# A change to a kernel

A Trainium2 kernel in raw Bass. Each change is traced through the code before it is run; then its result is given, and at the end why.

## The inputs

From the reference program:

~~~python
kernel_name = 'mk_gnn_ffn_d1_gnn_r32_9c66ad'
~~~

The reference program's inputs, by name, type and shape:

~~~text
x: float32 [3125, 256]
src: int32 [53125]
dst: int32 [53125]
L0_gnn_gcn_W: float32 [256, 256]
L0_gnn_gcn_b: float32 [256]
L0_gnn_lin_W: float32 [256, 256]
L0_gnn_lin_b: float32 [256]
L0_gnn_gate_W: float32 [256, 256]
L0_gnn_gate_b: float32 [256]
L0_gnn_bn_gamma: float32 [256]
L0_gnn_bn_beta: float32 [256]
L0_ffn_Wr: float32 [256, 8]
L0_ffn_br: float32 [8]
L0_ffn_ln_g: float32 [8, 256]
L0_ffn_ln_b: float32 [8, 256]
L0_ffn_W1: float32 [8, 256, 1024]
L0_ffn_b1: float32 [8, 1024]
L0_ffn_W2: float32 [8, 1024, 256]
L0_ffn_b2: float32 [8, 256]
~~~

## The kernel

This version passes the check below. Parts that the changes do not touch are left out, as marked.

~~~python
from contextlib import ExitStack
import concourse.bass as bass
from concourse import mybir
P = 128
F32, F16, I32 = mybir.dt.float32, mybir.dt.float16, mybir.dt.int32
ALU = mybir.AluOpType
ACT = mybir.ActivationFunctionType
AX = mybir.AxisListType.X
EPS = 1e-5
WINDOW = 64
SLOTS = 13
BASES = 8
OH = 6
SLOT_ROWS = 256
U = 2
LOW = 64
XN_SCALE = 1024.0
EXPONENT = 0x7F800000
def build_gnn_moe(nc, x, src, dst, gcn_W, gcn_b, lin_W, lin_b, gate_W, gate_b, bn_gamma, bn_beta,
                  Wr, br, ln_g, ln_b, W1, b1, W2, b2, out):
    N, D = x.shape
    E, _, H = W1.shape
    EDGES = src.shape[0]
    NT = -(-N // P)
    NPAD = NT * P
    KD, KH = D // P, H // P
    LAST = N - (NT - 1) * P
    BODY = 2 * SLOTS
    ET = BODY * 2 * E
    ROWS = ET // 4
    FULL = EDGES // (4 * P)
    TAIL = EDGES - FULL * 4 * P
    XG = (NT - 1) // 4
    CH = 400
    NCH = NPAD // CH
    ST = (2 * N + E * (SLOT_ROWS - 1)) // SLOT_ROWS
    SC = ST * SLOT_ROWS // P
    NB = ST // U
    HIGH = NPAD // LOW
    DUMP = 2 * NPAD
    EW = E * KD * H
# ... lines 42 to 45 left out
    CB = CG + E * KD
    CV = CB + E * KD
    PROWS = CV + 5 * KD
    t_dram = nc.dram_tensor("message_table", (NPAD, 2 * D), F16, kind="Internal").ap()
    xnT_dram = nc.dram_tensor("xnT_table", (P, KD, NPAD), F32, kind="Internal").ap()
    dinv_dram = nc.dram_tensor("dinv_row", (NT, P), F32, kind="Internal").ap()
    xn_dram = nc.dram_tensor("token_table", (NPAD, 2 * D), F16, kind="Internal").ap()
    y_dram = nc.dram_tensor("expert_rows", (DUMP + SC * P, D), F32, kind="Internal").ap()
    with ExitStack() as ctx:
        def sb(name, shape, dt):
            return ctx.enter_context(nc.sbuf_tensor(name, shape, dt))
        def sem(name):
            return ctx.enter_context(nc.semaphore(name))
        WALL = sb("WALL", [P, 4 * EW], F16)
# ... lines 60 to 63 left out
        mask_lo = WALL[:, 0:LOW * ET].rearrange("p (k t) -> p k t", t=ET)
        mask_hi = WALL[:, LOW * ET:(LOW + HIGH) * ET].rearrange("p (k t) -> p k t", t=ET)
        brow = WALL[0:1, 3 * EW:3 * EW + 2 * H].bitcast(F32)
        A = sb("A", [P, KD * NPAD], F32)
        B = sb("B", [P, KD * NPAD], F32)
        R = sb("R", [P, SLOTS * D], F32)
        S = sb("S", [P, KD * H], F32)
        AT = A[:].rearrange("p (k n) -> p k n", k=KD)
        BT = B[:].rearrange("p (k n) -> p k n", k=KD)
        BR = B[:].rearrange("p (t d) -> p t d", d=D)
        RS = R[:].rearrange("p (s d) -> p s d", d=D)
# ... lines 75 to 87 left out
        lo16 = R[:, 3 * ET:3 * ET + ET // 2].bitcast(F16)
        hi16 = R[:, 3 * ET + ET // 2:4 * ET].bitcast(F16)
        XN = [RS[:, 7, :], RS[:, 8, :]]
        XS = [RS[:, 9, :], RS[:, 10, :]]
        TS = [RS[:, 11, :], RS[:, 12, :]]
        TH = [RS[:, 0, :].bitcast(F16), RS[:, 1, :].bitcast(F16)]
# ... lines 94 to 96 left out
        DX = S[:, KD * D:KD * D + KD * CH].rearrange("p (k n) -> p k n", k=KD)
# ... lines 98 to 101 left out
        iota = sb("iota", [P, P], F32)
# ... lines 103 to 115 left out
        wp2 = small[:, 6:7]
# ... lines 117 to 120 left out
        iota_p = small[:, 24:25]
        zsc, zinv = small[:, 27:28], small[:, 28:29]
# ... lines 123 to 127 left out
        svx = A[:, 22 * P:22 * P + 6 * NT].rearrange("p (t v) -> p t v", v=6)
# ... lines 129 to 132 left out
        HN = [RS[:, 0, :], RS[:, 1, :]]
        V = [RS[:, 2, :], RS[:, 3, :]]
        VT = [RS[:, 4, :], RS[:, 5, :]]
        XH = [RS[:, 6, :].bitcast(F16), RS[:, 7, :].bitcast(F16)]
        WrS = RS[:, 8, 0:KD * E].rearrange("p (k e) -> p k e", k=KD)
        brS = RS[:, 8, 16:16 + E]
        NE = NT * E
        def rt(i):
            return A[:, i * 256:i * 256 + NE].rearrange("p (t e) -> p t e", e=E)
        tri = A[:, 20 * 256:20 * 256 + P]
        valid = A[:, 21 * 256:21 * 256 + NT]
        far = A[:, 21 * 256 + 32:21 * 256 + 32 + NT]
        iota16 = A[:, 22 * 256:22 * 256 + P // 2].bitcast(F16)
        LO = [A[:, 22 * 256 + 64 + 64 * i:22 * 256 + 128 + 64 * i].bitcast(F16) for i in range(2)]
        V2 = [A[:, 23 * 256 + 64 * (1 + i):23 * 256 + 64 * (2 + i)].bitcast(F16)
              .rearrange("p (v t) -> p v t", v=2) for i in range(2)]
        wts = route[:, 0:2 * NT].rearrange("p (k t) -> p k t", k=2)
        gidx = route[:, 2 * NT:2 * NT + SC].bitcast(I32)
        sidx = route[:, 2 * NT + SC:2 * NT + 2 * SC].bitcast(I32)
        exp_i = route[:, 2 * NT + 2 * SC:2 * NT + 2 * SC + ST].bitcast(I32)
        g0 = 2 * NT + 2 * SC + ST
        gi = route[:, g0:g0 + 4].bitcast(I32)
        si = route[:, g0 + 4:g0 + 8].bitcast(I32)
        XT16 = [A[:, 512 * i:512 * (i + 1)].bitcast(F16).rearrange("p (v k t) -> p v k t", v=2, k=KD) for i in range(2)]
        HF = A[:, 1024:3072]
        HHI = A[:, 3072:4096].bitcast(F16)
        HLO = A[:, 4096:5120].bitcast(F16)
        XGr = [RS[:, i, :].bitcast(F16) for i in range(4)]
        Y = [RS[:, 4 + i, :] for i in range(4)]
        FIN = [A[:, 2048 * i:2048 * (i + 1)].rearrange("p (t k d) -> p t k d", t=4, k=2) for i in range(2)]
        def ps(name, shape, dt=F32):
            return ctx.enter_context(nc.psum_tensor(name, shape, dt))
        PH = ps("ph", [P, 2048])
        Q = [PH[:, 512 * i:512 * (i + 1)] for i in range(4)]
        G = [PH[:, 0:1024].rearrange("p (m n) -> p m n", m=KD), PH[:, 1024:2048].rearrange("p (m n) -> p m n", m=KD)]
        PA = [ps("pa0", [P, 512]), ps("pa1", [P, 512])]
        PB = ps("pb", [P, 512])
        P16 = ps("p16", [P, 1024], F16)
        MS = [PA[0], PA[1], Q[1], Q[2]]
        s_const0, s_const, s_pads = sem("const0"), sem("const"), sem("pads")
        s_edges, s_xlast, s_par, s_gcnw, s_linw = (sem(n) for n in ("edges", "xlast", "par", "gcnw", "linw"))
        s_x = [sem(f"xin{i}") for i in range(4)]
# ... lines 175 to 177 left out
        s_edges_done, s_masks, s_hist, s_degsq, s_dinv = (
            sem(n) for n in ("edges_done", "masks", "hist", "degsq", "dinv"))
        s_par_T, s_params, s_mean, s_sq = (sem(n) for n in ("par_T", "params", "mean", "sq"))
# ... lines 181 to 204 left out
        s_xh_st = [sem(f"xh_st{i}") for i in range(2)]
        s_tri, s_sh, s_exp, s_msum, s_cnt, s_onehots, s_perm, s_routed = (
            sem(n) for n in ("tri", "sh", "exp", "msum", "cnt", "onehots", "perm", "routed"))
        s_b2 = sem("b2")
        s_xg = [sem(f"xg{i}") for i in range(4)]
        s_sc = [sem(f"sc{i}") for i in range(4)]
        s_gcopy, s_xgT, s_xt, s_h1, s_gelu, s_hs, s_y, s_yr = (
            sem(n) for n in ("gcopy", "xgT", "xt", "h1", "gelu", "hs", "y", "yr"))
        s_yload = [sem(f"yload{i}") for i in range(2)]
        s_fin0, s_fin, s_out = sem("fin0"), sem("fin"), sem("out")
        block = ctx.enter_context(nc.Block())
        ds = bass.ds
        @block.sync
        def _(sp):
            sp.wait_ge(s_pads, 3)
# ... lines 220 to 223 left out
            for i in range(4):
                sp.dma_start(BR[:, i * XG:(i + 1) * XG, :],
                             x[i * XG * P:(i + 1) * XG * P, :].rearrange("(t p) d -> p t d", p=P)).then_inc(s_x[i], 16)
            sp.dma_start(BR[0:LAST, NT - 1, :], x[(NT - 1) * P:N, :]).then_inc(s_xlast, 16)
            sp.dma_start(gcnW, gcn_W.rearrange("(k p) n -> p k n", p=P)).then_inc(s_gcnw, 16)
            sp.dma_start(linWv, lin_W.rearrange("(k p) n -> p k n", p=P)).then_inc(s_linw, 16)
            def store_tile(t, i):
                sp.wait_ge(s_xTc, t + 1)
                sp.dma_start(xnT_dram[:, :, ds(t * P, P)], XS[i].rearrange("p (k n) -> p k n", k=KD)).then_inc(s_xs_st[i], 16)
                sp.wait_ge(s_tlo, t + 1)
                sp.dma_start(t_dram[ds(t * P, P), :], TH[i]).then_inc(s_t_st[i], 16)
# ... lines 235 to 256 left out
            for c in range(NCH // 2):
                sp.dma_start(R[:, 2 * c * CH:2 * (c + 1) * CH],
                             dinv_dram.rearrange("t p -> (t p)")[2 * c * CH:2 * (c + 1) * CH].rearrange("(a n) -> a n", a=1)
                             .to_broadcast([P, 2 * CH])).then_inc(s_dbc[c], 16)
            sp.wait_ge(s_h, NCH)
            sp.wait_ge(s_xpad2, 1)
            for i in range(4):
                sp.dma_start(BR[:, i * XG:(i + 1) * XG, :],
                             x[i * XG * P:(i + 1) * XG * P, :].rearrange("(t p) d -> p t d", p=P)).then_inc(s_xr[i], 16)
            sp.dma_start(BR[0:LAST, NT - 1, :], x[(NT - 1) * P:N, :]).then_inc(s_xr[4], 16)
            sp.dma_start(WrS, Wr.rearrange("(k p) e -> p k e", p=P)).then_inc(s_wr, 16)
            sp.dma_start(brS, br.rearrange("(a e) -> a e", a=1).to_broadcast([P, E])).then_inc(s_wr, 16)
            sp.dma_start(S[:], b2.rearrange("(a e) d -> a (e d)", a=1).to_broadcast([P, E * D])).then_inc(s_b2, 16)
            def store_token(t, i):
                sp.wait_ge(s_xlo, t + 1)
                sp.dma_start(xn_dram[ds(t * P, P), :], XH[i]).then_inc(s_xh_st[i], 16)
            with sp.Fori(0, NT // 2) as g:
                for i in range(2):
                    store_token(g * 2 + i, i)
            store_token(NT - 1, 0)
            for i in range(4):
                sp.wait_ge(s_sc[i], 16 * NB)
            def load_y(g, i):
                sp.dma_start(FIN[i], y_dram[ds(g * 8 * P, 8 * P), :].rearrange("(t p k) d -> p t k d", p=P, k=2)
                             ).then_inc(s_yload[i], 16)
            def store_out(g):
                sp.wait_ge(s_fin, g * 4 + 4)
                sp.dma_start(out[ds(g * 4 * P, 4 * P), :].rearrange("(t p) d -> p t d", p=P),
                             BR[:, ds(g * 4, 4), :]).then_inc(s_out, 16)
            load_y(0, 0)
            load_y(1, 1)
            for g in range(NT // 4 - 2):
                store_out(g)
                load_y(g + 2, g % 2)
            store_out(NT // 4 - 2)
            sp.dma_start(FIN[0][0:LAST, 0, :, :], y_dram[(NT - 1) * 2 * P:(NT - 1) * 2 * P + 2 * LAST, :]
                         .rearrange("(p k) d -> p k d", k=2)).then_inc(s_yload[0], 16)
            store_out(NT // 4 - 1)
            sp.wait_ge(s_fin, NT)
            sp.dma_start(out[(NT - 1) * P:N, :], BR[0:LAST, NT - 1, :]).then_inc(s_out, 16)
            sp.wait_ge(s_out, 16 * (NT // 4 + 1))
            for i in range(2):
                sp.wait_ge(s_t_st[i], 16)
        @block.gpsimd
        def _(pool):
            pool.memset(edge_d, N).then_inc(s_pads, 1)
            pool.memset(edge_s, N).then_inc(s_pads, 1)
            pool.memset(BR[:, NT - 1, :], 0.0).then_inc(s_pads, 1)
            pool.memset(ident[:], 0.0).then_inc(s_const0, 1)
            pool.memset(ones[:], 1.0).then_inc(s_const, 1)
# ... lines 307 to 313 left out
            pool.wait_ge(s_const0, 1)
            pool.affine_select(out=ident[:], in_=ident[:], compare_op=ALU.not_equal, fill=1.0, base=0,
                               pattern=[[-1, P]], channel_multiplier=1).then_inc(s_const, 1)
            pool.wait_ge(s_edges_done, 1)
            for half in range(2):
                a, b = half * ET // 2, (half + 1) * ET // 2
                for j in range(HIGH):
                    last = pool.tensor_scalar(mask_hi[:, j, a:b], hi16[:, a:b], float(j), None, ALU.is_equal)
                last.then_inc(s_hi_masks, 1)
            pool.wait_ge(s_t_st[0], 16 * (NT - NT // 2))
            pool.wait_ge(s_t_st[1], 16 * (NT // 2))
            pool.wait_ge(s_edges_done, 1)
            pool.wait_ge(s_tT, NT)
# ... lines 327 to 329 left out
            def gather_body(n0, c0, round0):
                for r in range(2):
                    pool.tensor_copy(idx_ring[:, r * SLOTS:(r + 1) * SLOTS],
                                     src_i[:, ds(c0 + r * SLOTS, SLOTS)]).then_inc(s_idx, 1)
                    pool.wait_ge(s_idx, round0 + (r + 1))
                    for j in range(SLOTS):
                        pool.wait_ge(s_msg, n0 + (r * SLOTS + j + 1))
                        pool.sem_inc(s_hold, 1)
                        pool.indirect_dma_start(
                            out=RS[:, j, :].bitcast(F16), out_offset=None, in_=t_dram[:, :],
                            in_offset=bass.IndirectOffsetOnAxis(ap=idx_ring[:, r * SLOTS + j:r * SLOTS + j + 1], axis=0),
                        ).then_inc(s_slot[j], 16)
# ... lines 342 to 349 left out
            def dx(c):
                pool.wait_ge(s_tanh, c + 1)
                pool.wait_ge(s_dxg, c + 1)
                pool.tensor_tensor(DX, AT[:, :, ds(c * CH, CH)], BT[:, :, ds(c * CH, CH)], ALU.subtract).then_inc(s_dx, 1)
# ... lines 354 to 356 left out
            pool.wait_ge(s_h, NCH)
            pool.memset(BR[:, NT - 1, :], 0.0).then_inc(s_xpad2, 1)
            pool.wait_ge(s_hn, NT)
            pool.affine_select(out=tri, in_=ones[:], compare_op=ALU.is_gt, fill=0.0, base=0,
# ... lines 361 to 368 left out
            pool.wait_ge(s_routed, 1)
            pool.wait_ge(s_xh_st[0], 16 * (NT - NT // 2))
            pool.wait_ge(s_xh_st[1], 16 * (NT // 2))
            def gather_x(n, i, count, first):
                if not first:
                    pool.wait_ge(s_xgT, n - 1)
                pool.tensor_copy(gi[:, 2 * i:2 * i + 2], gidx[:, ds(n * 2, 2)]).then_inc(s_gcopy, 1)
                pool.wait_ge(s_gcopy, count)
                pool.sem_inc(s_hold, 1)
                for h in range(2):
                    j = 2 * i + h
                    pool.indirect_dma_start(out=XGr[j], out_offset=None, in_=xn_dram[:, :],
                                            in_offset=bass.IndirectOffsetOnAxis(ap=gi[:, j:j + 1], axis=0)
                                            ).then_inc(s_xg[j], 16)
# ... lines 383 to 395 left out
            def turn(b, first, gathers):
                for i in range(U):
                    n = b * U + i
                    if i < gathers:
                        gather_x(n + 3, 1 - i, n * 2 + 4, False)
                        scatter_y(n, b, i, n * 2 + 5, first)
                    else:
                        scatter_y(n, b, i, n + ST + 1, first)
# ... lines 404 to 411 left out
        def _(act):
# ... lines 413 to 416 left out
            for v, n in rows:
                act.dma_start(prow[r0:r0 + n, :], v).then_inc(s_par, 16)
                r0 += n
            act.wait_ge(s_mean, 1)
            act.activation(nst[:, 3, :], nst[:, 2, :], ACT.Sqrt, bias=epst, scale=1.0 / D).then_inc(s_sq, 1)
            act.wait_ge(s_hist, 1)
# ... lines 423 to 429 left out
            def copy_xT(t, i, first):
                act.wait_ge(s_xT, t + 1)
                if not first:
                    act.wait_ge(s_xs_st[i], (t - i) * 8)
                    act.wait_ge(s_xw, t - 1)
                act.activation(XS[i], Q[i][:, 0:D], ACT.Copy).then_inc(s_xTc, 1)
            def messages(t, i, first):
                act.wait_ge(s_xw, t + 1)
                if not first:
                    act.wait_ge(s_tT, t - 1)
                    act.wait_ge(s_tlo, t - 1)
                act.activation(TS[i], PA[i][:, 0:D], ACT.Copy, scale=nst[:, 5, ds(t, 1)]).then_inc(s_ts, 1)
                if not first:
                    act.wait_ge(s_t_st[i], (t - i) * 8)
                act.wait_ge(s_ts, t + 1)
                act.activation(TH[i][:, 0:D], TS[i], ACT.Copy).then_inc(s_thi, 1)
# ... lines 446 to 475 left out
            def tanh(c):
                act.wait_ge(s_zs, c + 1)
                for m in range(KD):
                    last = act.activation(AT[:, m, ds(c * CH, CH)], AT[:, m, ds(c * CH, CH)], ACT.Tanh,
                                          bias=params[:, CV + m:CV + m + 1], scale=zinv)
                last.then_inc(s_tanh, 1)
# ... lines 482 to 493 left out
            def norm_tile(t, i, first):
                if not first:
                    act.wait_ge(s_hT, t - 1)
                for m in range(KD):
                    last = act.activation(HN[i][:, m * P:(m + 1) * P], AT[:, m, ds(t * P, P)], ACT.Identity,
                                          bias=bbi[:, m:m + 1], scale=bsc[:, m:m + 1])
                last.then_inc(s_hn, 1)
# ... lines 501 to 510 left out
            def token(t, i, first):
                act.wait_ge(s_vT, t + 1)
                if not first:
                    act.wait_ge(s_log, t - 1)
                act.activation(VT[i], PA[i][:, 0:D], ACT.Copy).then_inc(s_vTc, 1)
                if not first:
                    act.wait_ge(s_xh_st[i], (t - i) * 8)
                act.activation(XH[i][:, 0:D], V[i], ACT.Copy).then_inc(s_xhi, 1)
            for i in range(2):
# ... lines 520 to 547 left out
        def _(pe):
# ... lines 549 to 562 left out
            pe.transpose(PB[:, 0:PROWS], prow[0:PROWS, :], ident[0:PROWS, 0:PROWS]).then_inc(s_par_T, 1)
            pe.wait_ge(s_gmax, 1)
            pe.transpose(PA[0][0:1, 0:P], wam, ident[:]).then_inc(s_gmax_pe, 1)
            pe.wait_ge(s_gmax, 2)
            pe.matmul(PA[1][:, 0:1], ones[0:1, :], wamr[0:1, :], start=True, stop=True).then_inc(s_gmax_pe, 1)
            for half in range(2):
                pe.wait_ge(s_masks, (half + 1) * (LOW // 8))
                pe.wait_ge(s_hi_masks, half + 1)
                if half == 0:
                    pe.wait_ge(s_edges_done, 1)
                for t in range(half * ET // 2, (half + 1) * ET // 2):
                    mm = pe.matmul(Q[0][0:LOW, 0:HIGH], mask_lo[:, :, t], mask_hi[:, :, t],
                                   start=(t == 0), stop=(t == ET - 1))
            mm.then_inc(s_hist, 1)
            pe.wait_ge(s_gcnw, 16)
            def x_T(t, i, first):
                pe.wait_ge(s_xn, t + 1)
                if not first:
                    pe.wait_ge(s_xTc, t - 1)
                for k in range(KD):
                    last = pe.transpose(Q[i][:, k * P:(k + 1) * P], XN[i][:, k * P:(k + 1) * P], ident[:])
                last.then_inc(s_xT, 1)
            def times_gcn(t, i, first):
                pe.wait_ge(s_xTc, t + 1)
                if not first:
                    pe.wait_ge(s_ts, t - 1)
                for k in range(KD):
                    last = pe.matmul(PA[i][:, 0:D], XS[i][:, k * P:(k + 1) * P], gcnW[:, k, :],
                                     start=(k == 0), stop=(k == KD - 1))
                last.then_inc(s_xw, 1)
            def t_T(t, i, first):
                pe.wait_ge(s_ts, t + 1)
                if not first:
                    pe.wait_ge(s_z0, t - 1)
                for k in range(KD):
                    last = pe.transpose(Q[2 + i][:, k * P:(k + 1) * P], TS[i][:, k * P:(k + 1) * P], ident[:])
                last.then_inc(s_tT, 1)
# ... lines 600 to 622 left out
            def sums(n0, round0, step=None):
                for k in range(BODY):
# ... lines 625 to 628 left out
                    pe.wait_ge(s_oh, n0 + (k + 1))
                    pe.wait_ge(s_zadd, n0 + (k + (3 if k < BODY % 4 else 1)))
                    for m in range(KD):
                        for v in range(2):
# ... lines 633 to 640 left out
            def top(u):
                pe.wait_ge(s_w_am, u + 1)
                pe.transpose(PB[0:1, 128:256], wam, ident[:]).then_inc(s_w_amT, 1)
            def spread(u):
                pe.wait_ge(s_w_amr, u + 1)
                pe.matmul(PB[:, 256:257], ones[0:1, :], wamr[0:1, :], start=True, stop=True).then_inc(s_w_bc, 1)
# ... lines 647 to 676 left out
                def step(k):
                    if k == 9:
                        top(e + E)
                    if k == 12:
                        spread(e + E)
# ... lines 682 to 688 left out
            def gate(c, i, first):
                pe.wait_ge(s_tanh, c + 1)
                if not first:
                    pe.wait_ge(s_dxg, c)
                for m in range(KD):
                    for k in range(KD):
                        last = pe.matmul(G[i][:, m, 0:CH], gateW[:, k, m * P:(m + 1) * P],
                                         AT[:, k, ds(c * CH, CH)], start=(k == 0), stop=(k == KD - 1))
                last.then_inc(s_gate, 1)
# ... lines 698 to 702 left out
            def rows_of(t, i, first):
                pe.wait_ge(s_hn, t + 1)
                if not first:
                    pe.wait_ge(s_x2, t - 1)
                for k in range(KD):
                    last = pe.transpose(PA[i][:, k * P:(k + 1) * P], HN[i][:, k * P:(k + 1) * P], ident[:])
                last.then_inc(s_hT, 1)
# ... lines 710 to 716 left out
            def v_T(t, i, first):
                pe.wait_ge(s_v, t + 1)
                if not first:
                    pe.wait_ge(s_vTc, t - 1)
                for k in range(KD):
                    last = pe.transpose(PA[i][:, k * P:(k + 1) * P], V[i][:, k * P:(k + 1) * P], ident[:])
                last.then_inc(s_vT, 1)
            def router(t, i):
                pe.wait_ge(s_vTc, t + 1)
                for k in range(KD):
                    last = pe.matmul(PB[:, ds(t * E, E)], VT[i][:, k * P:(k + 1) * P], WrS[:, k, :],
                                     start=(k == 0), stop=(k == KD - 1))
                last.then_inc(s_log, 1)
# ... lines 730 to 739 left out
            router(NT - 2, 1)
            router(NT - 1, 0)
            pe.wait_ge(s_msum, 1)
            pe.wait_ge(s_tri, 4)
            pe.matmul(Q[0][:, 0:NE], tri, rt(6).rearrange("p t e -> p (t e)"), start=True, stop=True)
            pe.matmul(Q[1][:, 0:NE], ones[:], rt(6).rearrange("p t e -> p (t e)"), start=True, stop=True).then_inc(s_cnt, 1)
            def place(g, first, last):
                for i in range(2):
                    pe.wait_ge(s_onehots, g * 2 + i + 1)
                    mm = pe.matmul(Q[2][:, 0:2 * SC], LO[i], V2[i].rearrange("p v t -> p (v t)"),
                                   start=first and i == 0, stop=last and i == 1)
                    mm.then_inc(s_perm, 1)
            place(0, True, False)
            with pe.Fori(1, NT - 1) as g:
                place(g, False, False)
            place(NT - 1, False, True)
            pe.wait_ge(s_routed, 1)
            def tokens_T(n, b, i, first):
                for h in range(2):
                    pe.wait_ge(s_xg[2 * i + h], (b + 1) * 16)
                if not first:
                    pe.wait_ge(s_xt, n)
                for h in range(2):
                    for q in range(4):
                        last = pe.transpose(P16[:, q * SLOT_ROWS + h * P:q * SLOT_ROWS + (h + 1) * P],
                                            XGr[2 * i + h][:, q * P:(q + 1) * P], ident16[:])
                last.then_inc(s_xgT, 1)
# ... lines 767 to 780 left out
            def down(n, e, first):
                if not first:
                    pe.wait_ge(s_yr, n * 2)
                for half in range(2):
                    pe.wait_ge(s_hs, n * 4 + 2 * (half + 1))
                    for c in range(half * KH // 2, (half + 1) * KH // 2):
                        for hv, w in ((HHI, W2hi), (HHI, W2lo), (HLO, W2hi)):
# ... lines 788 to 793 left out
            def expert(n):
                return pe.value_load(exp_i[0:1, ds(n, 1)], min_val=0, max_val=E - 1)
            def turn(b, first, last):
                before = None if first else expert(b * U - 1)
                es = [expert(b * U + i) for i in range(U)]
                for i in range(U):
                    n = b * U + i
                    if not (last and i == U - 1):
                        tokens_T(n + 1, b if i < U - 1 else b + 1, 1 - i, False)
                    up(n, es[i], i, first and i == 0)
                    if i or not first:
                        down(n - 1, es[i - 1] if i else before, first)
# ... lines 806 to 812 left out
        def _(dve):
            made = [0]
            def link(ins):
                made[0] += 1
                ins.then_inc(s_dve, 1)
                dve.wait_ge(s_dve, made[0])
# ... lines 819 to 831 left out
            def tiles_of(v):
                return v.rearrange("p (q c) -> p q c", c=4)
            def rows4(q):
                return q[:, 0:ET].rearrange("p (c q) -> p q c", c=4)
# ... lines 836 to 855 left out
            dve.tensor_copy(ident16[:], ident[:])
            def combine(sv):
                m_e, q_e, m_o, q_o = (sv[:, :, v:v + 1].rearrange("p t a -> p (t a)") for v in (1, 2, 4, 5))
                dve.tensor_tensor(nst[:, 0, :], m_e, m_o, ALU.add)
                dve.tensor_tensor(nst[:, 2, :], q_e, q_o, ALU.add)
                link(dve.tensor_tensor(nst[:, 1, :], m_e, m_o, ALU.subtract))
                link(dve.tensor_tensor(nst[:, 1, :], nst[:, 1, :], nst[:, 1, :], ALU.mult))
                dve.tensor_scalar(nst[:, 0, :], nst[:, 0, :], 0.5, None, ALU.mult)
                return dve.scalar_tensor_tensor(out=nst[:, 2, :], in0=nst[:, 1, :], scalar=D / 4.0, in1=nst[:, 2, :],
                                                op0=ALU.mult, op1=ALU.add)
            for i in range(4):
                dve.wait_ge(s_x[i], 16)
                with dve.Fori(i * XG, (i + 1) * XG) as t:
                    dve.bn_stats(svx[:, ds(t, 1), :].rearrange("p a v -> p (a v)"),
                                 BR[:, ds(t, 1), :].rearrange("p a d -> p (a d)"))
            dve.wait_ge(s_xlast, 16)
            link(dve.bn_stats(svx[:, NT - 1, :], BR[:, NT - 1, :]))
            combine(svx).then_inc(s_mean, 1)
            for half in range(2):
                a, b = half * ET // 2, (half + 1) * ET // 2
                with dve.Fori(0, LOW // 8) as g:
                    for j in range(8):
                        last = dve.tensor_scalar(mask_lo[:, ds(g * 8 + j, 1), a:b].rearrange("p a t -> p (a t)"),
                                                 lo16[:, a:b], iota[:, ds(g * 8 + j, 1)], None, ALU.is_equal)
                    last.then_inc(s_masks, 1)
                if half == 0:
                    dve.wait_ge(s_gcnw, 16)
                    dve.tensor_reduce(wam, S[:, 0:KD * D], AX, ALU.max, apply_absolute_value=True).then_inc(s_gmax, 1)
                    dve.wait_ge(s_gmax_pe, 1)
                    dve.tensor_reduce(wamr[0:1, :], PA[0][0:1, 0:P], AX, ALU.max).then_inc(s_gmax, 1)
            dve.wait_ge(s_gmax_pe, 2)
            link(dve.tensor_scalar(wmax, PA[1][:, 0:1], 1e-30, None, ALU.max))
            link(dve.tensor_scalar(wp2.bitcast(I32), wmax.bitcast(I32), EXPONENT, None, ALU.bitwise_and))
            link(dve.reciprocal(zsc, wp2))
            dve.tensor_scalar(zinv, wp2, 2.0 ** 15 / (2 * D) and (2 * D) / 2.0 ** 15, None, ALU.mult)
            link(dve.tensor_scalar(zsc, zsc, 2.0 ** 15 / (2 * D), None, ALU.mult))
            dve.wait_ge(s_sq, 1)
            dve.reciprocal(nst[:, 6, :], nst[:, 3, :]).then_inc(s_sq, 1)
            dve.wait_ge(s_degsq, 1)
            link(dve.reciprocal(dinv[:], nst[:, 4, :]))
            dve.tensor_scalar(nst[:, 5, :], dinv[:], zsc, None, ALU.mult).then_inc(s_dinv, 1)
            dve.wait_ge(s_sq, 2)
            def xn_tile(t, i, first):
                if not first:
                    dve.wait_ge(s_xT, t - 1)
                dve.tensor_scalar(XN[i], BR[:, ds(t, 1), :].rearrange("p a d -> p (a d)"), nst[:, 0, ds(t, 1)],
                                  nst[:, 6, ds(t, 1)], ALU.subtract, ALU.mult).then_inc(s_xn, 1)
            def t_low(t, i, first):
                dve.wait_ge(s_thi, t + 1)
                dve.tensor_tensor(TH[i][:, D:2 * D], TS[i], TH[i][:, 0:D], ALU.subtract).then_inc(s_tlo, 1)
            def z0_tile(t, i):
                dve.wait_ge(s_tT, t + 1)
                dve.tensor_copy(AT[:, :, ds(t * P, P)],
                                Q[2 + i][:, 0:D].rearrange("p (k n) -> p k n", k=KD)).then_inc(s_z0, 1)
# ... lines 910 to 927 left out
            def onehot(n0, c0, k):
                dve.wait_ge(s_msg, n0 + (SLOTS - OH + 1 + k))
                dve.tensor_scalar(oh[:, k % OH, :], iota_w[:], dst_rel[:, ds(c0 + k, 1)], None, ALU.is_equal).then_inc(s_oh, 1)
            def add(n0, base, k):
                dve.wait_ge(s_msg, n0 + (SLOTS + k + 1))
                dve.wait_ge(s_zadd, n0 + (k + 4))
                z = AT[:, :, ds(base, WINDOW)]
                dve.tensor_tensor(z, z, MS[k % 4][:, 0:KD * WINDOW].rearrange("p (m w) -> p m w", m=KD),
                                  ALU.add).then_inc(s_zadd, 1)
# ... lines 937 to 951 left out
            def row_max(u):
                dve.wait_ge(s_w_amT, u + 1)
                dve.tensor_reduce(wamr[0:1, :], PB[0:1, 128:256], AX, ALU.max).then_inc(s_w_amr, 1)
            def scale(u):
                dve.wait_ge(s_w_bc, u + 1)
                dve.tensor_scalar(wmax, PB[:, 256:257], 1e-30, None, ALU.max).then_inc(s_w_sc0, 1)
                dve.wait_ge(s_w_sc0, u * 3 + 1)
                dve.tensor_scalar(wp2.bitcast(I32), wmax.bitcast(I32), EXPONENT, None, ALU.bitwise_and).then_inc(s_w_sc0, 1)
                dve.wait_ge(s_w_sc0, u * 3 + 2)
                dve.reciprocal(wmax, wp2).then_inc(s_w_sc0, 1)
                dve.wait_ge(s_w_sc0, u * 3 + 3)
            def low_part(u, dest, hi):
                dve.wait_ge(s_w_hi, u + 1)
                dve.scalar_tensor_tensor(out=dest, in0=S[:], scalar=wsc, in1=hi, op0=ALU.mult,
                                         op1=ALU.subtract).then_inc(s_w_lo, 1)
# ... lines 967 to 1016 left out
            with dve.If(npass > 1):
                with dve.Fori(1, npass) as w:
                    dve.wait_ge(s_zadd, w * ET + 4)
                    dve.tensor_scalar(iota_w[:], iota_w[:], float(WINDOW), None, ALU.add).then_inc(s_passb, 1)
                    dve.tensor_scalar(base_i[:, :, 0:BODY], base_i[:, :, 0:BODY], float(WINDOW), float(NPAD - WINDOW), ALU.add,
                                      ALU.min).then_inc(s_passb, 1)
# ... lines 1023 to 1035 left out
            def mix(c, i):
                h = AT[:, :, ds(c * CH, CH)]
                dve.wait_ge(s_sig, c + 1)
                dve.wait_ge(s_dx, c + 1)
                dve.tensor_tensor(h, DX, G[i][:, :, 0:CH],
                                  ALU.mult).then_inc(s_dxg, 1)
                dve.wait_ge(s_dxg, c + 2)
                dve.tensor_tensor(h, h, BT[:, :, ds(c * CH, CH)], ALU.add).then_inc(s_mix, 1)
                dve.wait_ge(s_mix, c + 1)
                dve.tensor_scalar(h, h, 0.0, None, ALU.max).then_inc(s_h, 1)
                dve.wait_ge(s_h, c + 1)
            def node_stats(c, n):
                for m in range(KD):
                    last = dve.bn_stats(bsv[:, m, ds(c, 1), :].rearrange("p a v -> p (a v)"), AT[:, m, ds(c * CH, n)])
                return last
# ... lines 1051 to 1066 left out
            def x2_tile(t, i):
                v = BR[:, ds(t, 1), :].rearrange("p a d -> p (a d)")
                dve.wait_ge(s_hT, t + 1)
                dve.tensor_tensor(v, v, PA[i][:, 0:D], ALU.add).then_inc(s_x2, 1)
                dve.wait_ge(s_x2, t + 1)
                return dve.bn_stats(svh[:, ds(t, 1), :].rearrange("p a v -> p (a v)"), v)
# ... lines 1073 to 1078 left out
            link(x2_tile(NT - 1, 0))
            combine(svh).then_inc(s_var, 1)
            dve.wait_ge(s_sq1, 1)
            link(dve.reciprocal(nst[:, 6, :], nst[:, 3, :]))
# ... lines 1083 to 1088 left out
            def token(t, i, first):
                if not first:
                    dve.wait_ge(s_vT, t - 1)
                    dve.wait_ge(s_xlo, t - 1)
                dve.tensor_scalar(V[i], BR[:, ds(t, 1), :].rearrange("p a d -> p (a d)"), nst[:, 0, ds(t, 1)],
                                  nst[:, 7, ds(t, 1)], ALU.subtract, ALU.mult).then_inc(s_v, 1)
            def token_low(t, i):
                dve.wait_ge(s_xhi, t + 1)
                dve.tensor_tensor(XH[i][:, D:2 * D], V[i], XH[i][:, 0:D], ALU.subtract).then_inc(s_xlo, 1)
# ... lines 1098 to 1108 left out
            def bc_e(v):
                return v.rearrange("p (t a) -> p t a", a=1).to_broadcast([P, NT, E])
            def bc_t(v, n=E):
                return v.rearrange("p (a e) -> p a e", a=1).to_broadcast([P, NT, n])
# ... lines 1113 to 1115 left out
            TOT, INC, SL, TMP = rt(7), rt(8), rt(9), rt(10)
# ... lines 1117 to 1128 left out
            def choose(one, best, index):
                link(dve.tensor_reduce(best, PR, AX, ALU.max))
                link(dve.tensor_tensor(EQ, PR, bc_e(best), ALU.is_equal))
                link(dve.scalar_tensor_tensor(out=EQ, in0=EQ, scalar=-float(E), in1=bc_t(iota[:, E:2 * E]),
                                              op0=ALU.mult, op1=ALU.add))
                link(dve.tensor_reduce(index, EQ, AX, ALU.min))
                link(dve.tensor_tensor(one, bc_t(iota[:, 0:E]), bc_e(index), ALU.is_equal))
# ... lines 1136 to 1174 left out
                link(dve.tensor_copy(posi.rearrange("p (t k) -> p t k", k=2)[:, :, k:k + 1],
                                     pos.rearrange("p (t a) -> p t a", a=1)))
            link(dve.tensor_scalar(pi2, posi, P - 1, None, ALU.bitwise_and))
            link(dve.tensor_copy(lane, pi2))
            link(dve.tensor_scalar(pi2, posi, P.bit_length() - 1, None, ALU.arith_shift_right))
            link(dve.tensor_copy(tile_of, pi2))
            def onehots(g, first):
                for i in range(2):
                    n = g * 2 + i
                    if not first:
                        dve.wait_ge(s_perm, n - 1)
                    dve.tensor_scalar(LO[i], iota16, lane[:, ds(n, 1)], None, ALU.is_equal)
                    dve.tensor_scalar(V2[i][:, 0, :], iota16[:, 0:SC], tile_of[:, ds(n, 1)], iota[:, ds(n + 1, 1)],
                                      ALU.is_equal, ALU.mult)
                    dve.tensor_scalar(V2[i][:, 1, :], iota16[:, 0:SC], tile_of[:, ds(n, 1)], iota_p,
                                      ALU.is_equal, ALU.mult).then_inc(s_onehots, 1)
            onehots(0, True)
            with dve.Fori(1, NT) as g:
                onehots(g, False)
            ef = rt(15).rearrange("p t e -> p (t e)")[:, 0:ST]
            link(dve.tensor_scalar(ef, iota[:, 0:ST], tend[:, 0:1], None, ALU.is_ge))
            for e in range(1, E):
                link(dve.scalar_tensor_tensor(out=ef, in0=iota[:, 0:ST], scalar=tend[:, e:e + 1], in1=ef,
                                              op0=ALU.is_ge, op1=ALU.add))
            dve.tensor_scalar(exp_i, ef, float(E - 1), None, ALU.min)
            dve.wait_ge(s_perm, 2 * NT)
            v1, lane_s = Q[2][:, 0:SC], Q[2][:, SC:2 * SC]
            sf = [rt(16 + a).rearrange("p t e -> p (t e)")[:, 0:SC] for a in range(4)]
            slot_id = A[:, 21 * 256 + 64:21 * 256 + 64 + SC]
            filled, vi, vh, tok = sf
            link(dve.tensor_scalar(filled, v1, 0.0, None, ALU.is_gt))
            link(dve.tensor_scalar(vi.bitcast(I32), v1, -1.0, 0.0, ALU.add, ALU.max))
# ... lines 1207 to 1219 left out
            def expert(n):
                return dve.value_load(exp_i[0:1, ds(n, 1)], min_val=0, max_val=E - 1)
            def result(n, e, b, i, first):
                for h in range(2):
                    j = 2 * i + h
                    if h == 0:
                        dve.wait_ge(s_y, n * 2 + 2)
                    if not first:
                        dve.wait_ge(s_sc[j], b * 16)
                    dve.scalar_tensor_tensor(out=Y[j], in0=PA[h][:, 0:D], scalar=sc2[:, ds(e, 1)],
                                             in1=b2bc[:, ds(e, 1), :].rearrange("p a d -> p (a d)"),
                                             op0=ALU.mult, op1=ALU.add).then_inc(s_yr, 1)
            def split(n, e, half, first):
                c0, c1 = half * KH // 2 * SLOT_ROWS, (half + 1) * KH // 2 * SLOT_ROWS
                dve.wait_ge(s_gelu, n * KH + (half + 1) * KH // 2)
                if not first:
                    dve.wait_ge(s_y, n * 2 + (half - 1))
                dve.tensor_scalar(HHI[:, c0:c1], HF[:, c0:c1], shs[:, ds(e, 1)], None, ALU.mult).then_inc(s_hs, 1)
                dve.wait_ge(s_hs, n * 4 + (2 * half + 1))
                dve.scalar_tensor_tensor(out=HLO[:, c0:c1], in0=HF[:, c0:c1], scalar=shs[:, ds(e, 1)],
                                         in1=HHI[:, c0:c1], op0=ALU.mult, op1=ALU.subtract).then_inc(s_hs, 1)
            def step(n, e, before, b, i, first_tile, first_turn):
                split(n, e, 0, first_tile)
                if not first_tile:
                    result(n - 1, before, b, 1 - i, first_turn)
                split(n, e, 1, first_tile)
# ... lines 1246 to 1254 left out
            result(ST - 1, expert(ST - 1), NB - 1, 1, False)
            def final(t, y, rows):
                o = BR[0:rows, ds(t, 1), :].rearrange("p a d -> p (a d)")
                dve.scalar_tensor_tensor(out=o, in0=y[0:rows, 0, :], scalar=wts[0:rows, 0, ds(t, 1)], in1=o,
                                         op0=ALU.mult, op1=ALU.add).then_inc(s_fin0, 1)
                dve.wait_ge(s_fin0, t + 1)
                dve.scalar_tensor_tensor(out=o, in0=y[0:rows, 1, :], scalar=wts[0:rows, 1, ds(t, 1)], in1=o,
                                         op0=ALU.mult, op1=ALU.add).then_inc(s_fin, 1)
            with dve.Fori(0, NT // 8) as g:
                for i in range(2):
                    dve.wait_ge(s_yload[i], (g + 1) * 16)
                    for a in range(4):
                        final(g * 8 + i * 4 + a, FIN[i][:, a], P)
            dve.wait_ge(s_yload[0], (NT // 8 + 1) * 16)
            final(NT - 1, FIN[0][:, 0], LAST)
_INS = ['x', 'src', 'dst', 'L0_gnn_gcn_W', 'L0_gnn_gcn_b', 'L0_gnn_lin_W', 'L0_gnn_lin_b', 'L0_gnn_gate_W',
        'L0_gnn_gate_b', 'L0_gnn_bn_gamma', 'L0_gnn_bn_beta', 'L0_ffn_Wr', 'L0_ffn_br', 'L0_ffn_ln_g', 'L0_ffn_ln_b',
        'L0_ffn_W1', 'L0_ffn_b1', 'L0_ffn_W2', 'L0_ffn_b2']
def kernel(**inputs):
    import numpy as _np
    import concourse.bacc as _bacc
# ... lines 1276 to 1279 left out
    for name in _INS:
        a = _np.ascontiguousarray(inputs[name])
        arrays[f"in_{name}"] = a
        args.append(nc.dram_tensor(f"in_{name}", a.shape, _mybir.dt.from_np(a.dtype), kind="ExternalInput").ap())
    args.append(nc.dram_tensor("out_0", inputs["x"].shape, _mybir.dt.float32, kind="ExternalOutput").ap())
# ... lines 1285 to 1288 left out
~~~

## The check

Each version is built for the chip and then run in the instruction-level simulator with its race detector on. The run must end, and the outputs must be finite and agree with the reference within bounds. A version can fail by a data race, a semaphore race, a deadlock, NaN or inf, wrong values, a read of memory that it has not written, or a refusal by the build. The simulator fills memory that was never written with NaN and refuses most reads of bytes that still belong to an earlier tile. The race detector takes semaphore waits and drains, with what follows from them, as order. Queue order serves between TensorE's matmuls and transposes, except in the row-tile case below; on another engine it does not order a compute instruction's write after an earlier compute instruction's read, whatever the distance. It also counts as data races, when nothing orders them, two engines on one PSUM bank and 32-partition quadrant, reads included; two matmuls from different row tiles of one tiling mode into one bank and quadrant; and two Pool instructions in which different Q7 cores both read or both write the same 16 partitions, the cores being counted from each operand's start partition. A wait on an engine's compute instruction covers its earlier compute instructions. Most reads of SBUF or PSUM bytes last written under another tensor's name are refused, padding included.

## Change 1, to the kernel above

~~~diff
--- before.py
+++ after.py
@@ -10,6 +10,7 @@
 WINDOW = 64
 SLOTS = 13
 BASES = 8
+PART = 10
 OH = 6
 SLOT_ROWS = 256
 U = 2
@@ -143,9 +144,9 @@
         valid = A[:, 21 * 256:21 * 256 + NT]
         far = A[:, 21 * 256 + 32:21 * 256 + 32 + NT]
         iota16 = A[:, 22 * 256:22 * 256 + P // 2].bitcast(F16)
-        LO = [A[:, 22 * 256 + 64 + 64 * i:22 * 256 + 128 + 64 * i].bitcast(F16) for i in range(2)]
-        V2 = [A[:, 23 * 256 + 64 * (1 + i):23 * 256 + 64 * (2 + i)].bitcast(F16)
-              .rearrange("p (v t) -> p v t", v=2) for i in range(2)]
+        LO = R[:, 0:NT * P].bitcast(F16).rearrange("p (t n) -> p t n", n=P)
+        V2 = A[:, 0:2 * NT * SC].bitcast(F16).rearrange("p (v t n) -> p v t n", v=2, n=SC)
+        lt16 = A[:, 22 * 256 + 64:22 * 256 + 64 + 2 * NT].bitcast(F16).rearrange("p (v t) -> p v t", v=2)
         wts = route[:, 0:2 * NT].rearrange("p (k t) -> p k t", k=2)
         gidx = route[:, 2 * NT:2 * NT + SC].bitcast(I32)
         sidx = route[:, 2 * NT + SC:2 * NT + 2 * SC].bitcast(I32)
@@ -159,7 +160,7 @@
         HLO = A[:, 4096:5120].bitcast(F16)
         XGr = [RS[:, i, :].bitcast(F16) for i in range(4)]
         Y = [RS[:, 4 + i, :] for i in range(4)]
-        FIN = [A[:, 2048 * i:2048 * (i + 1)].rearrange("p (t k d) -> p t k d", t=4, k=2) for i in range(2)]
+        FIN = [A[:, 2048 * i:2048 * (i + 1)].rearrange("p (t k d) -> p t k d", t=4, k=2) for i in range(3)]
         def ps(name, shape, dt=F32):
             return ctx.enter_context(nc.psum_tensor(name, shape, dt))
         PH = ps("ph", [P, 2048])
@@ -210,7 +211,7 @@
         s_sc = [sem(f"sc{i}") for i in range(4)]
         s_gcopy, s_xgT, s_xt, s_h1, s_gelu, s_hs, s_y, s_yr = (
             sem(n) for n in ("gcopy", "xgT", "xt", "h1", "gelu", "hs", "y", "yr"))
-        s_yload = [sem(f"yload{i}") for i in range(2)]
+        s_yload = [sem(f"yload{i}") for i in range(3)]
         s_fin0, s_fin, s_out = sem("fin0"), sem("fin"), sem("out")
         block = ctx.enter_context(nc.Block())
         ds = bass.ds
@@ -283,15 +284,15 @@
                 sp.wait_ge(s_fin, g * 4 + 4)
                 sp.dma_start(out[ds(g * 4 * P, 4 * P), :].rearrange("(t p) d -> p t d", p=P),
                              BR[:, ds(g * 4, 4), :]).then_inc(s_out, 16)
-            load_y(0, 0)
-            load_y(1, 1)
-            for g in range(NT // 4 - 2):
+            for g in range(3):
+                load_y(g, g)
+            for g in range(NT // 4):
                 store_out(g)
-                load_y(g + 2, g % 2)
-            store_out(NT // 4 - 2)
-            sp.dma_start(FIN[0][0:LAST, 0, :, :], y_dram[(NT - 1) * 2 * P:(NT - 1) * 2 * P + 2 * LAST, :]
-                         .rearrange("(p k) d -> p k d", k=2)).then_inc(s_yload[0], 16)
-            store_out(NT // 4 - 1)
+                if g + 3 < NT // 4:
+                    load_y(g + 3, g % 3)
+                elif g + 3 == NT // 4:
+                    sp.dma_start(FIN[g % 3][0:LAST, 0, :, :], y_dram[(NT - 1) * 2 * P:(NT - 1) * 2 * P + 2 * LAST, :]
+                                 .rearrange("(p k) d -> p k d", k=2)).then_inc(s_yload[g % 3], 16)
             sp.wait_ge(s_fin, NT)
             sp.dma_start(out[(NT - 1) * P:N, :], BR[0:LAST, NT - 1, :]).then_inc(s_out, 16)
             sp.wait_ge(s_out, 16 * (NT // 4 + 1))
@@ -317,7 +318,7 @@
             pool.wait_ge(s_edges_done, 1)
             for half in range(2):
                 a, b = half * ET // 2, (half + 1) * ET // 2
-                for j in range(HIGH):
+                for j in range(HIGH // 2):
                     last = pool.tensor_scalar(mask_hi[:, j, a:b], hi16[:, a:b], float(j), None, ALU.is_equal)
                 last.then_inc(s_hi_masks, 1)
             pool.wait_ge(s_t_st[0], 16 * (NT - NT // 2))
@@ -566,7 +567,7 @@
             pe.wait_ge(s_gmax, 2)
             pe.matmul(PA[1][:, 0:1], ones[0:1, :], wamr[0:1, :], start=True, stop=True).then_inc(s_gmax_pe, 1)
             for half in range(2):
-                pe.wait_ge(s_masks, (half + 1) * (LOW // 8))
+                pe.wait_ge(s_masks, half + 1)
                 pe.wait_ge(s_hi_masks, half + 1)
                 if half == 0:
                     pe.wait_ge(s_edges_done, 1)
@@ -743,16 +744,12 @@
             pe.wait_ge(s_tri, 4)
             pe.matmul(Q[0][:, 0:NE], tri, rt(6).rearrange("p t e -> p (t e)"), start=True, stop=True)
             pe.matmul(Q[1][:, 0:NE], ones[:], rt(6).rearrange("p t e -> p (t e)"), start=True, stop=True).then_inc(s_cnt, 1)
-            def place(g, first, last):
-                for i in range(2):
-                    pe.wait_ge(s_onehots, g * 2 + i + 1)
-                    mm = pe.matmul(Q[2][:, 0:2 * SC], LO[i], V2[i].rearrange("p v t -> p (v t)"),
-                                   start=first and i == 0, stop=last and i == 1)
-                    mm.then_inc(s_perm, 1)
-            place(0, True, False)
-            with pe.Fori(1, NT - 1) as g:
-                place(g, False, False)
-            place(NT - 1, False, True)
+            for n in range(2 * NT):
+                if n % PART == 0:
+                    pe.wait_ge(s_onehots, n // PART + 1)
+                mm = pe.matmul(Q[2][:, 0:2 * SC].rearrange("p (v t) -> p v t", v=2), LO[:, n, :], V2[:, :, n, :],
+                               start=(n == 0), stop=(n == 2 * NT - 1))
+            mm.then_inc(s_perm, 1)
             pe.wait_ge(s_routed, 1)
             def tokens_T(n, b, i, first):
                 for h in range(2):
@@ -863,31 +860,29 @@
                 dve.tensor_scalar(nst[:, 0, :], nst[:, 0, :], 0.5, None, ALU.mult)
                 return dve.scalar_tensor_tensor(out=nst[:, 2, :], in0=nst[:, 1, :], scalar=D / 4.0, in1=nst[:, 2, :],
                                                 op0=ALU.mult, op1=ALU.add)
-            for i in range(4):
-                dve.wait_ge(s_x[i], 16)
-                with dve.Fori(i * XG, (i + 1) * XG) as t:
-                    dve.bn_stats(svx[:, ds(t, 1), :].rearrange("p a v -> p (a v)"),
-                                 BR[:, ds(t, 1), :].rearrange("p a d -> p (a d)"))
-            dve.wait_ge(s_xlast, 16)
-            link(dve.bn_stats(svx[:, NT - 1, :], BR[:, NT - 1, :]))
-            combine(svx).then_inc(s_mean, 1)
             for half in range(2):
                 a, b = half * ET // 2, (half + 1) * ET // 2
-                with dve.Fori(0, LOW // 8) as g:
-                    for j in range(8):
-                        last = dve.tensor_scalar(mask_lo[:, ds(g * 8 + j, 1), a:b].rearrange("p a t -> p (a t)"),
-                                                 lo16[:, a:b], iota[:, ds(g * 8 + j, 1)], None, ALU.is_equal)
-                    last.then_inc(s_masks, 1)
+                for j in range(LOW):
+                    dve.tensor_scalar(mask_lo[:, j, a:b], lo16[:, a:b], float(j), None, ALU.is_equal)
+                for j in range(HIGH // 2, HIGH):
+                    last = dve.tensor_scalar(mask_hi[:, j, a:b], hi16[:, a:b], float(j), None, ALU.is_equal)
+                last.then_inc(s_masks, 1)
                 if half == 0:
                     dve.wait_ge(s_gcnw, 16)
                     dve.tensor_reduce(wam, S[:, 0:KD * D], AX, ALU.max, apply_absolute_value=True).then_inc(s_gmax, 1)
                     dve.wait_ge(s_gmax_pe, 1)
                     dve.tensor_reduce(wamr[0:1, :], PA[0][0:1, 0:P], AX, ALU.max).then_inc(s_gmax, 1)
+            for t in range(NT):
+                if t % XG == 0:
+                    dve.wait_ge(s_x[t // XG] if t < 4 * XG else s_xlast, 16)
+                last = dve.bn_stats(svx[:, t, :], BR[:, t, :])
+            link(last)
+            combine(svx).then_inc(s_mean, 1)
             dve.wait_ge(s_gmax_pe, 2)
             link(dve.tensor_scalar(wmax, PA[1][:, 0:1], 1e-30, None, ALU.max))
             link(dve.tensor_scalar(wp2.bitcast(I32), wmax.bitcast(I32), EXPONENT, None, ALU.bitwise_and))
             link(dve.reciprocal(zsc, wp2))
-            dve.tensor_scalar(zinv, wp2, 2.0 ** 15 / (2 * D) and (2 * D) / 2.0 ** 15, None, ALU.mult)
+            dve.tensor_scalar(zinv, wp2, (2 * D) / 2.0 ** 15, None, ALU.mult)
             link(dve.tensor_scalar(zsc, zsc, 2.0 ** 15 / (2 * D), None, ALU.mult))
             dve.wait_ge(s_sq, 1)
             dve.reciprocal(nst[:, 6, :], nst[:, 3, :]).then_inc(s_sq, 1)
@@ -1178,26 +1173,29 @@
             link(dve.tensor_copy(lane, pi2))
             link(dve.tensor_scalar(pi2, posi, P.bit_length() - 1, None, ALU.arith_shift_right))
             link(dve.tensor_copy(tile_of, pi2))
-            def onehots(g, first):
-                for i in range(2):
-                    n = g * 2 + i
-                    if not first:
-                        dve.wait_ge(s_perm, n - 1)
-                    dve.tensor_scalar(LO[i], iota16, lane[:, ds(n, 1)], None, ALU.is_equal)
-                    dve.tensor_scalar(V2[i][:, 0, :], iota16[:, 0:SC], tile_of[:, ds(n, 1)], iota[:, ds(n + 1, 1)],
-                                      ALU.is_equal, ALU.mult)
-                    dve.tensor_scalar(V2[i][:, 1, :], iota16[:, 0:SC], tile_of[:, ds(n, 1)], iota_p,
-                                      ALU.is_equal, ALU.mult).then_inc(s_onehots, 1)
-            onehots(0, True)
-            with dve.Fori(1, NT) as g:
-                onehots(g, False)
+            link(dve.tensor_copy(lt16[:, 0, :], lane))
+            link(dve.tensor_copy(lt16[:, 1, :], tile_of))
+            dve.wait_ge(s_xh_st[0], 16 * (NT - NT // 2))
+            dve.wait_ge(s_xh_st[1], 16 * (NT // 2))
+            def spread_to(v, n):
+                return v.rearrange("p (t a) -> p t a", a=1).to_broadcast([P, PART, n])
+            for c in range(2 * NT // PART):
+                r = slice(c * PART, (c + 1) * PART)
+                dve.tensor_tensor(LO[:, r, :], spread_to(lt16[:, 0, r], P),
+                                  iota16.rearrange("p (a n) -> p a n", a=1).to_broadcast([P, PART, P]), ALU.is_equal)
+                link(dve.tensor_tensor(V2[:, 1, r, :], spread_to(lt16[:, 1, r], SC),
+                                       iota16[:, 0:SC].rearrange("p (a n) -> p a n", a=1).to_broadcast([P, PART, SC]),
+                                       ALU.is_equal))
+                link(dve.tensor_tensor(V2[:, 0, r, :], V2[:, 1, r, :], spread_to(iota16[:, c * PART + 1:(c + 1) * PART + 1], SC),
+                                       ALU.mult))
+                dve.tensor_scalar(V2[:, 1, r, :], V2[:, 1, r, :], iota_p, None, ALU.mult).then_inc(s_onehots, 1)
             ef = rt(15).rearrange("p t e -> p (t e)")[:, 0:ST]
             link(dve.tensor_scalar(ef, iota[:, 0:ST], tend[:, 0:1], None, ALU.is_ge))
             for e in range(1, E):
                 link(dve.scalar_tensor_tensor(out=ef, in0=iota[:, 0:ST], scalar=tend[:, e:e + 1], in1=ef,
                                               op0=ALU.is_ge, op1=ALU.add))
             dve.tensor_scalar(exp_i, ef, float(E - 1), None, ALU.min)
-            dve.wait_ge(s_perm, 2 * NT)
+            dve.wait_ge(s_perm, 1)
             v1, lane_s = Q[2][:, 0:SC], Q[2][:, SC:2 * SC]
             sf = [rt(16 + a).rearrange("p t e -> p (t e)")[:, 0:SC] for a in range(4)]
             slot_id = A[:, 21 * 256 + 64:21 * 256 + 64 + SC]
@@ -1260,13 +1258,12 @@
                 dve.wait_ge(s_fin0, t + 1)
                 dve.scalar_tensor_tensor(out=o, in0=y[0:rows, 1, :], scalar=wts[0:rows, 1, ds(t, 1)], in1=o,
                                          op0=ALU.mult, op1=ALU.add).then_inc(s_fin, 1)
-            with dve.Fori(0, NT // 8) as g:
-                for i in range(2):
-                    dve.wait_ge(s_yload[i], (g + 1) * 16)
-                    for a in range(4):
-                        final(g * 8 + i * 4 + a, FIN[i][:, a], P)
-            dve.wait_ge(s_yload[0], (NT // 8 + 1) * 16)
-            final(NT - 1, FIN[0][:, 0], LAST)
+            for g in range(NT // 4):
+                dve.wait_ge(s_yload[g % 3], (g // 3 + 1) * 16)
+                for a in range(4):
+                    final(g * 4 + a, FIN[g % 3][:, a], P)
+            dve.wait_ge(s_yload[NT // 4 % 3], (NT // 12 + 1) * 16)
+            final(NT - 1, FIN[NT // 4 % 3][:, 0], LAST)
 _INS = ['x', 'src', 'dst', 'L0_gnn_gcn_W', 'L0_gnn_gcn_b', 'L0_gnn_lin_W', 'L0_gnn_lin_b', 'L0_gnn_gate_W',
         'L0_gnn_gate_b', 'L0_gnn_bn_gamma', 'L0_gnn_bn_beta', 'L0_ffn_Wr', 'L0_ffn_br', 'L0_ffn_ln_g', 'L0_ffn_ln_b',
         'L0_ffn_W1', 'L0_ffn_b1', 'L0_ffn_W2', 'L0_ffn_b2']
~~~

### Trace

1. The diff in order.
- Adds `PART = 10`.
- `LO` moves to `R[:, 0:NT*P]`, `V2` to `A[:, 0:2*NT*SC]`; `lt16` is new at `A` 22*256+64.
- `FIN` and `s_yload` go from two to three. SP's output loop is rewritten.
- Pool builds only the first half of `mask_hi`. PE waits `s_masks` at `half + 1`.
- PE placement becomes one static loop with one `s_perm` increment.
- DVE builds masks first, with the upper half of `mask_hi`; `bn_stats` over x follows. `zinv` constant is simplified.
- DVE one-hots become five chunks. `s_perm` wait becomes 1. The final loop uses three buffers.

2. Sizes. `WrS` fits before column 16 with KD=2, so E=8; `XT16` gives KD=2, D=256. NPAD must divide by 400 and by 128, so NT=25, NPAD=3200, XG=6, HIGH=50. ET=26*16=416. `V2` formerly held 128 fp16 for two values, so SC=64, ST=32. `A` has 6400 fp32 columns, `R` 3328.

3. Bounds. `LO` takes 3200 fp32 = 6400 fp16 = 50x128, inside 3328. `V2` takes 3200 fp32 = 2x50x64 fp16. `lt16` takes 5696..5746, behind `iota16` (5632..5696). `FIN[2]` is 4096..6144, inside 6400. All fit. Only one semaphore is added.

4. Mask counts. For each half DVE increments `s_masks` once, on its last `mask_hi` op. PE waits 1, then 2. Pool writes j 0..24, DVE 25..49, so all 50 rows are written and none twice. PE waits both semaphores, and half 1 writes columns 208..415 while half 0 reads 0..207. The bytes are disjoint.

5. Are `lo16` and `hi16` safe to read on DVE at the new place? The old `link(dve.bn_stats(...))` stood between the edge work and the masks; now it does not. The Trainium skill (VectorE page) warns that DRAIN does not make a same-engine read after write safe. The lines that write `lo16` and `hi16` are left out, as is any link on them. `hi16` is first read 64 instructions after the mask block begins. The printed lines neither show a missing wait nor confirm one, so this remains an open risk.

6. Can the new order hang? DVE after half 0 waits `s_gcnw` and `s_gmax_pe` 1. PE gives that after `s_gmax` 1, and its printed predecessors need the parameter rows, whose DMAs ACT issues before `act.wait_ge(s_mean, 1)`, and `ident`, which Pool builds. PE's histogram needs masks only. ACT waits `s_mean`, then `s_hist`; DVE reaches `combine` without needing either. No cycle is visible.

7. `bn_stats` trips: t=0, 6, 12, 18 wait `s_x[0..3]`; t=24 gives 24 < 24 false, so `s_xlast`. The last is linked, and the link covers its predecessors before `combine` reads. `z0_tile` later overwrites `A` after `combine`'s links. The `zinv` value is unchanged because `x and y` yields y for nonzero x.

8. One-hot values. `LO[:, t, :]` compares the lane with 0..127. `V2[:, 1]` is the tile match; `V2[:, 0]` is it times `iota16[:, c*10+1 : c*10+11]`, that is 1..10 for c=0, 21..30 for c=2, 41..50 for c=4. The old scalar was `iota` column n+1, the same number. The lanes, the tile matches and the multipliers are integers at most 128, exact in fp16. `V2[:, 1]` is then multiplied by `iota_p`, as before.

9. Order within a chunk. The match is linked before the multiply reads it. The multiply is linked before the in-place `iota_p` product overwrites its input. That last op increments `s_onehots`, and waiting on it covers `LO`. PE waits 1 at n=0, 3 at n=20, 5 at n=40; 50/10 = 5 increments exist. Each chunk has its own bytes, so removing the two-buffer `s_perm` wait costs nothing.

10. PE operands: stationary `LO[:, n, :]` is 128x128 fp16, moving is [128, 2, 64] with a fixed outer step, output 128 fp32 columns in bank `Q[2]`. Start only at n=0, stop at n=49, so one group accumulates. `s_perm` rises once, after the last, and DVE waits 1. The skill states that matmuls complete in order. This is sound.

11. Who still uses `R` when `LO` is written? `XH` in slots 6 and 7 is being stored by SP. DVE waits `s_xh_st[0]` at 16*13 and `s_xh_st[1]` at 16*12, the full totals. Those stores follow `s_xlo`, thus `s_xhi`, so ACT's reads of `V` are over. `VT` and `WrS` are read by `router`, before the logits that routing needed. Pool's `XGr` gathers come after `s_routed`, beyond PE's last `LO` read. SP issues the stores without needing routing, so the wait ends.

12. Who still uses `A[0:3200]`, that is rt(0) to half of rt(12)? `rt(6)` is read by PE under `s_cnt`, on which the counts depend. `lane` and `tile_of` are copied to `lt16` through links before `V2` is written. `ef` is rt(15), `sf` rt(16..19), `slot_id` 5440. `tend` is read afterwards and its place is left out. No printed line puts it inside the range, though this too stays unconfirmed.

13. Output loop, NT//4=6. Loads 0,1,2 fill `FIN[0..2]`. After `store_out(g)` (waits `s_fin` 4, 8, 12) loads 3,4,5 go to 0,1,2. At g=3, after `s_fin` 16, the tail goes to `FIN[0]`. DVE waits 16,16,16,32,32,32, then on `s_yload[0]` 25//12+1 = 3, so 48; it receives three DMAs. Each reload follows the consuming reads, so increments cannot mix. `s_out` totals 16*7.

14. `FIN[2]` first load covers `HLO` (4096..5120). SP waits all `s_sc` at 16*NB; the last scatter follows `result`, which follows `s_y` and PE's last reads of `HLO`. Routing scratch above 5120 is finished by `s_routed`. The span is free on the printed lines.

15. Legality: the new DVE mask and one-hot ops are fp16 SBUF operands with at most one fp32 [P,1] scalar, every operand starts at partition 0, and Pool touches no PSUM. Broadcast inputs have step 0, which is a legal read.

16. Forecast: no printed line gives a fault. The riskiest shown access is `LO` over the `XH` slots, closed by DVE's two `s_xh_st` waits. What remains is the unseen ordering of `hi16`/`lo16` and the place of `tend`; a failure there would most likely be a data race. A pass is the likelier result.

Verdict before the run: it passes the check (chance of passing: 72 in 100).

### Result

The version passed the check.

## Why change 1 passed

A near version failed with a data race:

~~~text
RaceCondition: Single-core race (core 0)
WRITE(R) without proper synchronization with prior op READ(R) that updates xh_st0 to 208, but this WRITE only waited on xh_st0 >= 192. The prior op is SDMA packets on HWDGE queue of SP (qSPDynamicHW) engines 0,1,2,3,4,5,6,7,8,9,10,11,12,13,14,15 (#116 on engine 0).
Prior Instruction I-190 :  SP DMACopy wait:S[xlo]>=25 out=[dt.float16@token_table_set+1572864:[[512, 128], [1, 512]]] in=[dt.float16@R_set+3072:[[6656, 128], [1, 512]]] queue=qSPDynamicHW mode=Copy oob_is_err=True cce_op=AluOpType.bypass single_packet=False ant_dge_precooked=True  update:S[xh_st0]+=16
[cut]
~~~

From that version to this one:

~~~diff
--- before.py
+++ after.py
@@ -1176,4 +1176,6 @@
             link(dve.tensor_copy(lt16[:, 0, :], lane))
             link(dve.tensor_copy(lt16[:, 1, :], tile_of))
+            dve.wait_ge(s_xh_st[0], 16 * (NT - NT // 2))
+            dve.wait_ge(s_xh_st[1], 16 * (NT // 2))
             def spread_to(v, n):
                 return v.rearrange("p (t a) -> p t a", a=1).to_broadcast([P, PART, n])
~~~

The riskiest new access is `LO` over `R[:, 0:NT * P]`. With NT=25 it spans fp32 columns 0..3199, and `XH[0]` and `XH[1]` lie inside it at 1536..1791 and 1792..2047.

SP reads those slots in `sp.dma_start(xn_dram[ds(t * P, P), :], XH[i])`. The rule that decides comes from the DMA page: only the full semaphore increment shows that a DMA has finished. Before a compute write over the bytes that a store from SP reads, as here, the check also demands a wait that reaches it or one from which it follows.

`XH[0]` serves t = 0, 2, ..., 24, which is 13 stores, so the full count is 208. `XH[1]` has 12 stores, so 192. `dve.wait_ge(s_xh_st[0], 16 * (NT - NT // 2))` and its partner ask for exactly these before the first `LO` write.

The near version lacks both lines. Its message names I-190, which reads `R_set+3072` in fp16, i.e. 6 x 512, slot 6, and stores row 1572864 / 512 = 3072 = 24 x 128, the last tile. The write had waited only for `xh_st0 >= 192`. That value likely came through ACT's `act.wait_ge(s_xh_st[i], (t - i) * 8)` at t=24. The writer's line is cut; it is likely the `LO` chunk c=2, fp32 columns 1280..1919.

In the passing kernel before the change, `LO` lay in `A`, and Pool's own full waits stood before its gathers into `R`.

On a chip. No chip run of this version is shown, and a pass in the simulator leaves that open.

The trace in hindsight. The forecast was right, and step 11 decided it: it named `XH` under `LO` and the full totals 16*13 and 16*12. The near version's message confirms the first, 208 on `xh_st0`; the second follows from the count of the stores.

Step 6 is false in "PE's histogram needs masks only". PE also runs `pe.wait_ge(s_edges_done, 1)` at half 0, and comes to the loop after its `s_gmax` waits of 1 and 2. DVE supplies both `s_gmax` increments before half 1, and the run ended, so there is no cycle.

Step 5 (`lo16`, `hi16`) and step 12 (`tend`) left doubts that rested on left-out lines. The pass shows that the checker found no race or wrong value there; it does not show which unprinted line orders them. Step 14 asserted that routing scratch is finished by `s_routed`, partly from left-out lines.

To carry over. When a buffer is moved over bytes that outgoing DMAs still read, count the stores per semaphore and check that the new writer's wait reaches the full total, including the last store, and not merely the value another engine needed to reuse the slot.
